# A change to a kernel

A Trainium2 kernel in raw Bass. Each change is traced through the code before it is run; then its result is given, and at the end why.

## The inputs

From the reference program:

~~~python
kernel_name = 'mk_seq_postln_d1_jaxref_r4_eff9ad'
_drawn_inputs = setup_inputs
def setup_inputs(seed: int=0):
    np.random.seed(seed)
    _w = jnp.asarray
    def _L0_attn_setup():
        import jax, jax.numpy as jnp
        import numpy as np
        import math
        def _alibi_slopes(n_heads):
            def pow2(n):
                start = 2 ** (-2 ** (-(math.log2(n) - 3)))
                return [start ** i for i in range(n)]
            if math.log2(n_heads).is_integer():
                slopes = pow2(n_heads)
            else:
                closest = 2 ** math.floor(math.log2(n_heads))
                slopes = pow2(closest) + _alibi_slopes(2 * closest).tolist()[0::2][:n_heads - closest]
            return np.asarray(slopes, dtype=np.float32)
        key = jax.random.key(seed)
        ks = jax.random.split(key, 4)
        B, L, D = (2, 512, 256)
        s = 1.0 / math.sqrt(D)
        return {'x': jax.random.normal(ks[0], (B, L, D), jnp.float32), 'Wqkv': jax.random.normal(ks[1], (D, 3 * D), jnp.float32) * s, 'bqkv': jnp.zeros((3 * D,), jnp.float32), 'Wout': jax.random.normal(ks[2], (D, D), jnp.float32) * s, 'bout': jnp.zeros((D,), jnp.float32)}
    _L0_attn_in = _L0_attn_setup()
    def _L0_ffn_setup():
        import math
        import jax, jax.numpy as jnp
        import numpy as np
        NUM_EXPERTS = 8
        TOP_K = 2
        CAPACITY_FACTOR = 1.0
        B, S, H, I = (4, 512, 256, 1024)
        key = jax.random.key(seed)
        k_x, k_rw, k_wi, k_wo = jax.random.split(key, 4)
        x = jax.random.normal(k_x, (B, S, H), dtype=jnp.float32)
        lim = math.sqrt(6.0 / (H + NUM_EXPERTS))
        router_w = jax.random.uniform(k_rw, (NUM_EXPERTS, H), minval=-lim, maxval=lim, dtype=jnp.float32)
        router_b = jnp.zeros((NUM_EXPERTS,), dtype=jnp.float32)
        experts_inter = jax.random.normal(k_wi, (NUM_EXPERTS - 1, H, I), dtype=jnp.float32) / math.sqrt(H)
        experts_out = jax.random.normal(k_wo, (NUM_EXPERTS - 1, I, H), dtype=jnp.float32) / math.sqrt(I)
        return {'x': x, 'router_w': router_w, 'router_b': router_b, 'experts_inter': experts_inter, 'experts_out': experts_out}
    _L0_ffn_in = _L0_ffn_setup()
    _d = {'L0_attn_x': _L0_attn_in['x'], 'L0_attn_Wqkv': _L0_attn_in['Wqkv'], 'L0_attn_bqkv': _L0_attn_in['bqkv'], 'L0_attn_Wout': _L0_attn_in['Wout'], 'L0_attn_bout': _L0_attn_in['bout'], 'L0_ffn_router_w': _L0_ffn_in['router_w'], 'L0_ffn_router_b': _L0_ffn_in['router_b'], 'L0_ffn_experts_inter': _L0_ffn_in['experts_inter'], 'L0_ffn_experts_out': _L0_ffn_in['experts_out']}
    _x0 = _d['L0_attn_x']
    _d['L0_attn_x'] = jax.random.normal(jax.random.fold_in(jax.random.key(seed), 1), (2, 2048, 256), dtype=_x0.dtype)
    del _x0
    return _d
def setup_inputs(seed=0):
    import zlib
    import numpy as np
    out = dict(_drawn_inputs(seed))
    spreads = {'L0_attn_bqkv': (0.0, 0.1), 'L0_attn_bout': (0.0, 0.1), 'L0_ffn_router_b': (0.0, 0.1)}
    factors = {}
    for name, (base, spread) in spreads.items():
        noise = np.random.default_rng([zlib.crc32(name.encode()), seed]).standard_normal(out[name].shape)
        drawn = base * np.exp(spread * noise) if base else spread * noise
        out[name] = jnp.asarray(drawn.astype(out[name].dtype))
    for name, factor in factors.items():
        out[name] = (out[name] * factor).astype(out[name].dtype)
    return out
~~~

## The kernel

This version passes the check below. Parts that the changes do not touch are left out, as marked.

~~~python
import concourse.bass as bass
from concourse import mybir
from contextlib import ExitStack
import itertools
import math
F32 = mybir.dt.float32
BF16 = mybir.dt.bfloat16
I32 = mybir.dt.int32
ALU = mybir.AluOpType
ACT = mybir.ActivationFunctionType
AX = mybir.AxisListType
B, L, D, H = 2, 2048, 256, 16
HD = D // H
T = B * L
E, EX, F = 8, 7, 1024
# ... lines 16 to 18 left out
CH = 512
NCH = T // CH
TPC = CH // P
NT = T // P
KB = L // P
QG = L // CH
PAIRS = 6
Q_PARTS = ((0, 3), (1, 2), (2, 1))
K_PARTS = (3, 2, 1)
ROW_M = PAIRS * HD
ROW_POS = ROW_M + 3
POS = 12
ROWS = ROW_POS + POS
RIGHT, LEFT, DIAG = range(3)
SLOT_BANKS = 3
TILES = KB * QG
# ... lines 35 to 39 left out
STACKS = 3
ST = CAP // P
LOT_PLACE, LOT_TILE, LOT_TAKEN, LOT_W = 0, 1, 2, 3
LOT = 6
PICKS = 2
# ... lines 45 to 50 stand in the diff
def reach(h):
    return math.ceil(GONE / slope(h) / 16) * 16
WIDTH = SLOT_BANKS * CH
GROUPS = 4
def band_plan(h):
    chunks, at = [[]], 0
    for kb in range(KB):
        k0 = kb * P
        a, end = max(0, k0 - reach(h)), min(L, k0 + P + reach(h))
        while a < end:
            z = min(end, a + WIDTH - at)
# ... lines 62 to 66 left out
            if z < end or at == WIDTH:
                chunks.append([])
                at = 0
            a = z
    return [c for c in chunks if c]
def own_column(piece):
    kb, a, z, at = piece
    return at + kb * P - a if a <= kb * P < z else None
def score_cuts(piece):
    kb, a, z, at = piece
# ... lines 77 to 81 left out
def value_runs(piece):
    kb, a, z, at = piece
# ... lines 84 to 101 left out
ITEMS = [(b, h) for b in range(B) for heavy in range(H // 2, H) for h in (heavy, heavy - H // 2)]
PLANS = [band_plan(h) for h in range(H)]
CHAIN = [(n, r) for n, (b, h) in enumerate(ITEMS) for r in range(len(PLANS[h]))]
FIRST = [CHAIN.index((n, 0)) for n in range(len(ITEMS))]
LAST = [c - 1 for c in FIRST[1:]] + [len(CHAIN) - 1]
# ... lines 107 to 135 left out
def stack_rows(ver):
    return (RIGHT, ROW_POS) if ver == DIAG else (ver, ROWS)
def chunk_tiles(ch):
    return [(n // QG, n % QG) for n in range(ch * SLOT_BANKS, min((ch + 1) * SLOT_BANKS, TILES))]
def blocks_done(ch):
    return min((ch + 1) * SLOT_BANKS, TILES) // QG if ch >= 0 else 0
def ring_user_before(b, ch):
    if ch >= RING:
# ... lines 144 to 149 stand in the diff
    load(t["w_out"][:, :, :], wout.rearrange("(k p) n -> p k n", p=P))
    for s in range(TPC):
        load(t["b_out"][:, s, :], bout.rearrange("(a n) -> a n", a=1).broadcast_to([P, D]))
        load(t["router_bias"][:, s, :], router_b.rearrange("(a n) -> a n", a=1).broadcast_to([P, E]))
    for k in range(2):
        load(t["router_wT"][:, k, :], router_w[:, k * P:(k + 1) * P].rearrange("e p -> p e"),
             allow_slow_non_contiguous=True)
def load_expert(sp, t, w1_dram, w2_dram, e, par):
    one = slice(e, e + 1) if isinstance(e, int) else bass.ds(e, 1)
    sp.dma_start(t["w1"][par][:, :, :], w1_dram[one, :, :].rearrange("e (k p) n -> p (e k) n", p=P))\
# ... lines 160 to 167 stand in the diff
        def sem(name):
            return ctx.enter_context(nc.semaphore(name))
        xin = [sb(f"xin{p}", [P, TPC, D], F32) for p in range(2)]
        xT = [sb(f"xT{p}", [P, 2, CH], F32) for p in range(2)]
# ... lines 172 to 174 left out
        split = [sb(f"split{m}", [P, 3, CH], BF16) for m in range(4)]
        rest = [sb(f"rest{m}", [P, CH], F32) for m in range(4)]
# ... lines 177 to 180 left out
        xT_a = sem("xT_evacuated_by_act")
        xT_v = sem("xT_evacuated_by_dve")
        qk_mm = sem("qk_mm")
        hi_done = sem("hi_part_done")
# ... lines 185 to 191 stand in the diff
        heads_of = sb("heads_of_rows", [P, 2, H], BF16)
        norm_max = sb("norm_max", [H, 2, NCH], F32)
        top_norm = sb("top_norm", [H, 2, B], F32)
# ... lines 195 to 205 stand in the diff
        n_done = sem("norm_done")
# ... lines 207 to 215 stand in the diff
        blank_done = sem("blank_done")
        blank_out = sem("blank_out")
        dist_done = sem("dist_done")
        block = ctx.enter_context(nc.Block())
        @block.sync
        def _(sp):
            sp.dma_start(nslope[:, :], slopes).then_inc(slopes_in, 16)
            sp.dma_start(w[:, :, :], wqkv.rearrange("(k p) n -> p k n", p=P)).then_inc(w_in, 16)
            sp.dma_start(bcol[:, :], bqkv[0:2 * D].rearrange("(m p) -> p m", p=P),
                         allow_slow_non_contiguous=True).then_inc(w_in, 16)
            for r in range(2):
                sp.dma_start(bv[:, r, :], bqkv[2 * D:3 * D].rearrange("(a n) -> a n", a=1).broadcast_to([P, D]))\
                  .then_inc(w_in, 16)
            sp.wait_ge(blank_done, 1)
# ... lines 230 to 248 stand in the diff
            pe.sem_inc(xT_mm, 4)
            pe.sem_inc(v_mm, 4)
            pe.sem_inc(n_mm, 2)
            pe.wait_ge(t["ident_done"], 2)
# ... lines 253 to 261 left out
            def qk(i, par):
                pe.wait_ge(xT_a, i * 2 + par + 2)
                pe.wait_ge(xT_v, i * 2 + par + 2)
                for m in range(4):
                    pe.wait_ge(rest_done, i * 8 + par * 4 + m + 1)
                    if m >= 2:
                        pe.wait_ge(n_done, i * 4 + par * 2 + m - 1)
# ... lines 269 to 281 left out
            def norms(i, par):
                for side in range(2):
                    pe.wait_ge(rest_done, i * 8 + par * 4 + side + 7)
                    for m in range(2):
                        pe.wait_ge(sq_done, i * 8 + par * 4 + side * 2 + m + 5)
                        mm = pe.matmul(ps[0:H, 4 + side, :], heads_of[:, m, :], square[side * 2 + m][:, :],
# ... lines 288 to 294 stand in the diff
                    transposes(i + par, 1 - par)
                    norms(i, par)
            last = NCH // 2 - 1
            qk(last, 0)
            v_product(last, 0)
            transposes(last, 1)
            norms(last, 0)
# ... lines 302 to 308 stand in the diff
            act.sem_inc(xT_a, 1)
            act.sem_inc(sq_done, 4)
            def hi(i, par, m):
                act.wait_ge(qk_mm, i * 8 + par * 4 + m + 1)
                act.wait_ge(parts_out[m], (i * 2 + par) * 48 + 48)
                act.wait_ge(sq_done, i * 8 + par * 4 + m + 1)
                act.activation(split[m][:, 0, :], ps[:, 2 + m, :], ACT.Identity, bias=bcol[:, m:m + 1])\
                   .then_inc(hi_done, 1)
            def mid(i, par, m):
                act.wait_ge(rest_done, i * 8 + par * 4 + m + 5)
                act.activation(split[m][:, 1, :], rest[m][:, :], ACT.Copy).then_inc(mid_done, 1)
            def load_x(c, par):
                act.dma_start(xin[par][:, :, :], x[bass.ds(c * TPC, TPC), :, :].rearrange("t p n -> p t n"))\
                   .then_inc(x_in[par], 16)
            def chunk(i, par, more):
                act.wait_ge(xT_mm, i * 4 + par * 2 + 5)
                act.wait_ge(v_mm, i * 4 + par * 2 + 2)
                act.activation(xT[par][:, 0, :], ps[:, 0, :], ACT.Copy).then_inc(xT_a, 1)
                hi(i, par, 0)
                if more:
                    act.wait_ge(xT_mm, i * 4 + par * 2 + 6)
                    load_x(i * 2 + (par + 2), par)
                for m in range(1, 4):
                    hi(i, par, m)
                    mid(i, par, m - 1)
                mid(i, par, 3)
            for par in range(2):
                load_x(par, par)
            act.wait_ge(slopes_in, 16)
            act.wait_ge(dist_done, 3)
# ... lines 339 to 351 stand in the diff
            dve.sem_inc(rest_done, 4)
            dve.sem_inc(lo_done, 4)
            dve.sem_inc(v_done, 2)
            dve.sem_inc(n_done, 2)
            for m in range(4):
                dve.sem_inc(parts_out[m], 48)
            for b in range(B):
                dve.memset(t["v_heads"][b][:, :, HD:32], 1.0)
            dve.memset(blank[:, :, :], 0.0).then_inc(blank_done, 1)
            dve.wait_ge(dist_done, 2)
            dve.scalar_tensor_tensor(out=dist[:, :], in0=near[:, 0, :], scalar=-1.0, in1=near[:, 0, :],
                                     op0=ALU.mult, op1=ALU.max).then_inc(dist_done, 1)
            dve.wait_ge(w_in, 64)
            dve.tensor_scalar(w[:, :, 0:D], w[:, :, 0:D], HD ** -0.5, None, ALU.mult).then_inc(scaled, 1)
            dve.tensor_scalar(bcol[:, 0:2], bcol[:, 0:2], HD ** -0.5, None, ALU.mult).then_inc(scaled, 1)
            dve.wait_ge(scaled, 2)
            def take_rest(i, par, m):
                dve.wait_ge(hi_done, i * 8 + par * 4 + m + 1)
                dve.wait_ge(lo_done, i * 8 + par * 4 + m + 1)
# ... lines 371 to 373 left out
            def lo(i, par, m):
                dve.wait_ge(mid_done, i * 8 + par * 4 + m + 1)
                dve.tensor_tensor(split[m][:, 2, :], rest[m][:, :], split[m][:, 1, :], ALU.subtract)\
                   .then_inc(lo_done, 1)
            def evacuate(i, par):
                dve.wait_ge(xT_mm, i * 4 + par * 2 + 6)
                dve.wait_ge(v_mm, i * 4 + par * 2 + 2)
                dve.tensor_copy(xT[par][:, 1, :], ps[:, 1, :]).then_inc(xT_v, 1)
            def parts_and_v(i, par):
                take_rest(i, par, 0)
                for m in range(1, 4):
                    take_rest(i, par, m)
                    lo(i, par, m - 1)
                lo(i, par, 3)
                for pair in range(2):
                    dve.wait_ge(v_mm, i * 4 + par * 2 + pair + 5)
                    dve.tensor_tensor(t["v"][:, bass.ds((i * 2 + par) * TPC + pair * 2, 2), :],
                                      ps[:, 6 + pair, :].rearrange("p (s n) -> p s n", s=2), bv[:, :, :],
                                      ALU.add).then_inc(v_done, 1)
            def top_norms(n):
                for side in range(2):
# ... lines 395 to 437 stand in the diff
            pool.memset(ident[:, :], 0.0).then_inc(step, 1)
            pool.wait_ge(step, 1)
            pool.affine_select(out=ident[:, :], in_=ident[:, :], compare_op=ALU.not_equal, fill=1.0, base=0,
                               pattern=[[-1, P]], channel_multiplier=1).then_inc(step, 1)
# ... lines 442 to 444 left out
            pool.memset(zeros[:, :], 0.0).then_inc(of_done, 1)
            pool.memset(heads_of[:, :, :], 1.0).then_inc(of_done, 1)
            pool.wait_ge(of_done, 2)
            pool.affine_select(out=heads_of[:, :, :], in_=heads_of[:, :, :], compare_op=ALU.is_ge, fill=0.0, base=0,
                               pattern=[[P, 2], [-HD, H]], channel_multiplier=1).then_inc(of_done, 1)
            pool.wait_ge(of_done, 3)
# ... lines 451 to 463 stand in the diff
    with ExitStack() as ctx:
        def sb(name, shape, dt):
# ... lines 466 to 473 stand in the diff
        row_max = sb("row_max", [P, KB], F32)
        neg_max = sb("neg_max", [KB, P], F32)
        max_rest = sb("max_rest", [KB, P], F32)
        max_parts = sb("max_parts", [KB, 3, P], BF16)
        o_sb = [sb(f"o_sum{b}", [P, CH], F32) for b in range(B)]
# ... lines 479 to 485 stand in the diff
        max_step = sem("max_step")
        max_T = sem("max_T")
        max_ready = sem("max_ready")
        max_in = [sem(f"max_in{b}") for b in range(B)]
        vh_done = sem("vh_done")
        scored = sem("scored")
        expd = sem("expd")
# ... lines 493 to 497 left out
        o_step = sem("o_step")
        o_ready = sem("o_ready")
        hold = sem("attn_hold")
# ... lines 501 to 526 stand in the diff
                  .then_inc(x_in[c], 16)
        def store_heads(sp, h, b):
            for g in range(QG):
                sp.dma_start(heads_dram[b, bass.ds(h * HD, HD), g * CH:(g + 1) * CH],
                             o_out[b][32 * g:32 * g + HD, :]).then_inc(o_stored[b], 16)
        def divide(dve, item):
            dve.stream_shuffle(o_den[:, :], o_sb[0][:, :], [HD] * 32).then_inc(o_step, 1)
# ... lines 534 to 536 left out
        def banded_sync(sp):
            def store_turned_heads(n):
                b, h = ITEMS[n]
                sp.wait_ge(o_ready, n + 1)
                at = h * HD % P
                turned = heads[at:at + HD, h * HD // P, b * L:(b + 1) * L].rearrange("d (j g i) -> d g j i", g=GROUPS, i=P)
                for g in range(GROUPS):
# ... lines 544 to 558 stand in the diff
            for n in range(len(ITEMS) - STACKS, len(ITEMS)):
                store_turned_heads(n)
            sp.wait_ge(vh_done, len(ITEMS))
            load_rows(sp, 1)
            for buf in range(2):
                sp.wait_ge(o_stored[buf], 16 * GROUPS * (len(ITEMS) // 2))
        def banded_tensor(pe):
            def score(c):
                n, r = CHAIN[c]
                if r == 0:
                    pe.wait_ge(stack_in[n % STACKS], (n // STACKS + 1) * 16 * (LOADS + 1))
                if c >= 2:
                    pe.wait_ge(expd, c - 1)
                for piece in chunk_of(c):
                    kb = piece[0]
                    for ver, a, z, at in score_cuts(piece):
                        ver, rows = stack_rows(ver)
# ... lines 576 to 582 left out
                mm.then_inc(scored, 1)
# ... lines 584 to 612 left out
        def banded_scalar(act):
            for c in range(CHUNK_COUNT):
                act.wait_ge(scored, c + 1)
                if c >= RING:
                    act.wait_ge(pv_done, c - RING + 1)
                kb, a, z, at = chunk_of(c)[-1]
# ... lines 619 to 622 left out
        def near_blocks(eng, c, odd, done):
# ... lines 624 to 626 left out
            for at in own_blocks(c, odd):
                here = prob[:, c % RING, at:at + P]
                eng.tensor_tensor(here, here, near[:, h, :], ALU.mult).then_inc(done, 1)
        def banded_vector(dve):
            def take(n):
                dve.wait_ge(pv_done, LAST[n] + 1)
# ... lines 633 to 635 left out
            def spread(n):
# ... lines 637 to 639 left out
                dve.stream_shuffle(o_den[:, :], o_sb[n % 2][:, :], [HD] * 32).then_inc(o_step, 1)
            def invert(n, quarter):
                dve.wait_ge(o_step, n * (1 + QG) + 1)
                mine = slice(quarter * P, (quarter + 1) * P)
                dve.reciprocal(o_rec[:, mine], o_den[:, mine]).then_inc(o_step, 1)
            def scale(n):
                dve.wait_ge(o_step, (n + 1) * (1 + QG))
# ... lines 647 to 652 stand in the diff
                for n, step in steps:
                    if step == TAKE:
                        take(n)
                    elif step == SPREAD:
                        spread(n)
                    elif step == SCALE:
                        scale(n)
                    else:
                        invert(n, step - INVERT)
        def banded_gpsimd(pool):
            for c in range(CHUNK_COUNT):
                n, r = CHAIN[c]
                if r == 0:
                    b, h = ITEMS[n]
                    if n >= 2:
                        pool.wait_ge(pv_done, LAST[n - 2] + 1)
                    pool.tensor_copy(vh[n % 2][:, :, 0:HD], t["v"][:, b * KB:(b + 1) * KB, h * HD:(h + 1) * HD])\
# ... lines 670 to 679 stand in the diff
                                     max_parts[:, part, :]).then_inc(max_in[b], 16)
                    sp.wait_ge(o_ready, h * 2 + b + 1)
                    store_heads(sp, h, b)
            for b in range(B):
                sp.wait_ge(o_stored[b], 64 * (H + 1))
            sp.wait_ge(vh_done, 2 * H + 2)
            for b in range(B):
                load_rows(sp, b)
                sp.dma_start(heads[:, :, b * L:(b + 1) * L], heads_dram[b, :, :].rearrange("(k p) n -> p k n", p=P))\
                  .then_inc(heads_in, 16)
            sp.wait_ge(heads_in, 32)
        def general_tensor(pe):
            pe.sem_inc(scored, 2 * CHUNKS)
# ... lines 693 to 699 stand in the diff
                        if u >= 3:
                            pe.wait_ge(unit_done, h * (4 * KB) + b * 2 * KB + u - 2)
                        for bank in range(2):
                            k0 = half * 1024 + bank * CH
                            cuts = sorted({k0, k0 + CH, *(c for c in (i * P, i * P + P) if k0 < c < k0 + CH)})
                            for a, z in zip(cuts, cuts[1:]):
                                ver = RIGHT if z <= i * P else LEFT if a >= i * P + P else DIAG
                                ver, rows = stack_rows(ver)
                                mm = pe.matmul(ps[:, 2 * (u % 3) + bank, a - k0:z - k0],
                                               q_st[b][0:rows, i * P:(i + 1) * P], k_st[b][0:rows, ver, a:z],
# ... lines 710 to 715 left out
                    def score(ch):
                        if ch >= 2:
                            pe.wait_ge(expd, h * (2 * CHUNKS) + (b + 2) * CHUNKS + ch - 1)
                        for n, (kb, g) in enumerate(chunk_tiles(ch)):
# ... lines 720 to 722 left out
                            for a, z in zip(cuts, cuts[1:]):
                                ver = LEFT if z <= k0 else RIGHT if a >= k0 + P else DIAG
                                ver, rows = stack_rows(ver)
                                mm = pe.matmul(ps[:, bank, a - q0:z - q0], k_st[b][0:rows, ver, k0:k0 + P],
                                               q_st[b][0:rows, a:z], start=True, stop=True)
                        mm.then_inc(scored, 1)
                    def pv(kb):
                        if kb == 0:
                            pe.wait_ge(o_read, h * 2 + b + 1)
                        last = (QG * kb + QG - 1) // SLOT_BANKS
                        pe.wait_ge(expd, h * (2 * CHUNKS) + (b + 2) * CHUNKS + last + 1)
# ... lines 734 to 747 left out
        def general_scalar(act):
            act.sem_inc(expd, 2 * CHUNKS)
            with act.Fori(0, H) as h:
                for b in range(B):
                    for ch in range(CHUNKS):
                        act.wait_ge(scored, h * (2 * CHUNKS) + (b + 2) * CHUNKS + ch + 1)
# ... lines 754 to 761 left out
        def general_vector(dve):
            dve.sem_inc(o_read, 2)
            for b in range(B):
                dve.sem_inc(o_stored[b], 64)
            with dve.Fori(0, H) as h:
                for b in range(B):
                    for u in range(2 * KB):
                        i, half = divmod(u, 2)
                        dve.wait_ge(unit_mm, h * (4 * KB) + b * 2 * KB + u + 1)
                        if i * P // 1024 == half:
                            bank, a = divmod(i * P - half * 1024, CH)
                            here = ps[:, 2 * (u % 3) + bank, a:a + P]
                            dve.scalar_tensor_tensor(out=here, in0=dist[:, :], scalar=nslope[:, bass.ds(h, 1)],
                                                     in1=here, op0=ALU.mult, op1=ALU.add).then_inc(unit_bias, 1)
# ... lines 776 to 780 left out
                    step = h * 10 + b * 5
# ... lines 782 to 860 left out
def route_phase(nc, t, w1_dram, w2_dram, x1_dram, acc_dram, ps):
    with ExitStack() as ctx:
        def sb(name, shape, dt):
            return ctx.enter_context(nc.sbuf_tensor(name, shape, dt))
        def sem(name):
            return ctx.enter_context(nc.semaphore(name))
# ... lines 867 to 869 left out
        shape = [P, NT, E]
# ... lines 871 to 875 left out
        shift = [sb(f"shift_rows{p}", [P, TPC], F32) for p in range(2)]
# ... lines 877 to 892 left out
        rest = sb("weight_rest", shape, F32)
# ... lines 894 to 921 left out
        shift_done = sem("shift_rows_done")
# ... lines 923 to 928 left out
        step = sem("route_step")
# ... lines 930 to 1030 left out
            def root(n):
                act.wait_ge(mv_done, (n + 1) * TPC)
                if n >= 2:
                    act.wait_ge(rs_done, n - 1)
                act.activation(sd[n % 2][:, :], mv[n % 2][:, :, 1], ACT.Sqrt, bias=eps[:, 0:1]).then_inc(sd_done, 1)
# ... lines 1036 to 1041 left out
            def evacuate(n):
                if n >= 2:
                    act.wait_ge(lg_mm, n - 1)
                for k in range(2):
                    act.wait_ge(x1_mm, n * 2 + k + 1)
                    act.activation(x1T[n % 2][:, k, :], ps[:, 4 + k, :], ACT.Copy).then_inc(x1_done, 1)
# ... lines 1048 to 1233 left out
def expert_phase(nc, t, w1_dram, w2_dram, x1_rows, acc_dram, acc_rows, out, ps):
    with ExitStack() as ctx:
        def sb(name, shape, dt):
            return ctx.enter_context(nc.sbuf_tensor(name, shape, dt))
        def sem(name):
            return ctx.enter_context(nc.semaphore(name))
# ... lines 1240 to 1256 left out
        hold = sem("expert_hold")
# ... lines 1258 to 1263 left out
        with nc.Block() as block:
# ... lines 1265 to 1316 left out
            def _(dve):
# ... lines 1318 to 1320 left out
                def expert(e, par):
                    one = slice(e, e + 1) if isinstance(e, int) else bass.ds(e, 1)
# ... lines 1323 to 1334 left out
            def _(pool):
                def gather(e, par):
                    one = slice(e, e + 1) if isinstance(e, int) else bass.ds(e, 1)
# ... lines 1338 to 1347 left out
                def add(e, par):
# ... lines 1349 to 1371 left out
        shift = [sb(f"minus_mean_rstd{p}", [P, TPC], F32) for p in range(2)]
# ... lines 1373 to 1378 left out
        shift_done = sem("minus_mean_rstd_done")
# ... lines 1380 to 1383 left out
        with nc.Block() as block:
# ... lines 1385 to 1393 left out
            def _(act):
                act.wait_ge(eps_done, 1)
                def root(n):
                    act.wait_ge(mv_done, n * 4 + 4)
                    act.wait_ge(rs_done, n + 1)
                    act.activation(sd[:, :], mv[:, :, 1], ACT.Sqrt, bias=eps[:, 0:1]).then_inc(sd_done, 1)
                def normalise(n, q):
                    act.wait_ge(shift_done, n + 1)
                    for s in range(TPC):
                        rows = one_tile(n, s)
# ... lines 1404 to 1406 left out
                    act.dma_start(out[bass.ds(n * TPC, TPC), :, :].rearrange("t p n -> p t n"),
                                  sums[:, bass.ds(n * TPC, TPC), :]).then_inc(stored, 16)
# ... lines 1409 to 1418 left out
                act.wait_ge(stored, 16 * NCH)
            @block.vector
            def _(dve):
                dve.sem_inc(rs_done, 1)
                dve.sem_inc(ln_done, 2 * TPC)
                for q in range(4):
                    dve.sem_inc(a_in[q], 16)
                dve.memset(eps[:, :], EPS).then_inc(eps_done, 1)
                with dve.Fori(0, NCH // 4) as i:
                    for q in range(4):
# ... lines 1429 to 1433 left out
                        dve.sem_inc(hold, 1)
# ... lines 1435 to 1440 left out
                        dve.scalar_tensor_tensor(out=shift[q % 2][:, :], in0=mv[:, :, 0], scalar=-1.0,
                                                 in1=rstd[q % 2][:, :], op0=ALU.mult, op1=ALU.mult)\
                           .then_inc(shift_done, 1)
                        dve.wait_ge(shift_done, n + 1)
def build(nc, x, wqkv, bqkv, wout, bout, router_w, router_b, w1, w2, q_pos, k_pos, slopes, out):
    def dram(name, shape, dt):
        return nc.dram_tensor(name, shape, dt, kind="Internal").ap()
    q_pos, k_pos = q_pos.bitcast(BF16), k_pos.bitcast(BF16)
    parts_dram = dram("qk_parts", (2, H, 3, HD, T), BF16)
    shift_dram = dram("shift_rows", (B, H, 3, CH), BF16)
    heads_dram = dram("head_outputs", (B, D, L), F32)
    x1 = dram("x1_rows", (T + CAP, D), F32)
    x1_dram = x1.rearrange("(t p) n -> t p n", p=P)
    acc = dram("token_sums", (T + CAP, D), F32)
    acc_dram = acc.rearrange("(t p) n -> t p n", p=P)
    x_t = x.rearrange("b (t p) n -> (b t) p n", p=P)
    out_t = out.rearrange("b (t p) n -> (b t) p n", p=P)
    with ExitStack() as ctx:
        t = {
            "bounded": ctx.enter_context(nc.sbuf_tensor("bounded", [1, 1], I32)),
            "ident": ctx.enter_context(nc.sbuf_tensor("ident", [P, P], F32)),
            "token_ids": ctx.enter_context(nc.sbuf_tensor("token_ids", [P, P], I32)),
            "beyond": ctx.enter_context(nc.sbuf_tensor("beyond", [P, ST], F32)),
            "slot_weight": ctx.enter_context(nc.sbuf_tensor("slot_weight", [P, EX, ST], F32)),
            "slot_token": ctx.enter_context(nc.sbuf_tensor("slot_token", [P, EX, ST], I32)),
            "w_out": ctx.enter_context(nc.sbuf_tensor("w_out", [P, 2, D], F32)),
            "b_out": ctx.enter_context(nc.sbuf_tensor("b_out", [P, TPC, D], F32)),
            "router_wT": ctx.enter_context(nc.sbuf_tensor("router_wT", [P, 2, E], F32)),
            "router_bias": ctx.enter_context(nc.sbuf_tensor("router_bias", [P, TPC, E], F32)),
            "route_w_in": ctx.enter_context(nc.semaphore("route_w_in")),
            "ident_done": ctx.enter_context(nc.semaphore("ident_done")),
        }
        ps = ctx.enter_context(nc.psum_tensor("ps", [P, 8, 512], F32))
        t["v"] = ctx.enter_context(nc.sbuf_tensor("v", [P, NT, D], F32))
        t["heads"] = ctx.enter_context(nc.sbuf_tensor("heads", [P, 2, T], F32))
        t["x_in"] = [ctx.enter_context(nc.semaphore(f"x_rows_in{c}")) for c in range(NCH)]
# ... lines 1477 to 1485 stand in the diff
        t["expert_w_in"] = [ctx.enter_context(nc.semaphore(f"expert_w_in{p}")) for p in range(2)]
        route_phase(nc, t, w1, w2, x1_dram, acc_dram, ps)
        expert_phase(nc, t, w1, w2, x1, acc_dram, acc, out_t, ps)
_INS = ["L0_attn_x", "L0_attn_Wqkv", "L0_attn_bqkv", "L0_attn_Wout", "L0_attn_bout",
# ... lines 1490 to 1497 left out
def shape_constants():
    import numpy as np
    start = 2 ** (-2 ** (-(np.log2(H) - 3)))
    slopes = np.asarray([start ** i for i in range(H)], np.float32)
    parts, rest = [], slopes.copy()
    for _ in range(3):
        parts.append(bf16_value(bf16_bits(rest)))
        rest = rest - parts[-1]
    pos = np.arange(L)
    hi, lo = (pos // P) * P, pos % P
    q_pos = np.zeros((H, 3 + POS, L), np.float32)
    k_pos = np.zeros((H, 2, 3 + POS, L), np.float32)
    for p in range(3):
        for r, (part, of_query) in enumerate([(hi, True), (hi, False), (lo, True), (lo, False)]):
            row = 3 + 4 * p + r
# ... lines 1513 to 1536 left out
~~~

## The check

Each version is built for the chip and then run in the instruction-level simulator with its race detector on. The run must end, and the outputs must be finite and agree with the reference within bounds. A version can fail by a data race, a semaphore race, a deadlock, NaN or inf, wrong values, a read of memory that it has not written, or a refusal by the build. The simulator fills memory that was never written with NaN and refuses most reads of bytes that still belong to an earlier tile.

## Change 1, to the kernel above

~~~diff
--- before.py
+++ after.py
@@ -45,6 +45,8 @@
 HIT_TILES = 8
 HIT_SLOTS = 4
 LIMIT = 32.0
+BOUND_STEPS = 3
+SHIFT_AT = QG
 GONE = 104.0
 def slope(h):
     return 2.0 ** (-h / 2)
@@ -144,6 +146,46 @@
         return b, ch - RING
     last = max(c for c in range(CHUNKS) if c % RING == ch % RING)
     return b - 1, last
+LOADS = (1 + 3) + (1 + 3)
+def load_stacks(sp, t, parts_dram, q_pos, k_pos, h, b, k, q_row):
+    q_st, k_st, stack_in = t["q_stack"][k], t["k_stack"][k], t["stack_in"][k]
+    head = slice(h, h + 1) if isinstance(h, int) else bass.ds(h, 1)
+    cols = slice(b * L, (b + 1) * L)
+    row = 0
+    for part, times in Q_PARTS:
+        sp.dma_start(q_st[row:row + times * HD, :],
+                     parts_dram[0, head, part, :, cols].broadcast_to([times, HD, L])).then_inc(stack_in, 16)
+        row += times * HD
+    sp.dma_start(q_st[q_row:ROWS, :], q_pos[head, q_row - ROW_M:, :].rearrange("h r n -> (h r) n"))\
+      .then_inc(stack_in, 16)
+    row = 0
+    for parts in K_PARTS:
+        rows = parts * HD
+        sp.dma_start(k_st[row:row + rows, :, :],
+                     parts_dram[1, head, 0:parts, :, cols].rearrange("h p d n -> (p d) h n")
+                     .broadcast_to([rows, 2, L])).then_inc(stack_in, 16)
+        row += rows
+    sp.dma_start(k_st[ROW_M:ROWS, :, :], k_pos[head, :, :, :].rearrange("h v r n -> (h r) v n"))\
+      .then_inc(stack_in, 16)
+def load_shift_rows(sp, t, shift_dram, h, b, k):
+    sp.dma_start(t["q_stack"][k][ROW_M:ROW_POS, :].rearrange("r (g n) -> r g n", g=QG),
+                 shift_dram[b, h:h + 1, :, :].rearrange("h r n -> r h n").broadcast_to([3, QG, CH]))\
+      .then_inc(t["stack_in"][k], 16)
+def widen_shift(dve, t, b, at):
+    shift, rest, parts, wide = t["shift"], t["shift_rest"], t["shift_parts"], t["shift_wide"]
+    step, one = t["shift_step"], slice(b, b + 1)
+    dve.tensor_copy(parts[:, 0, one], shift[:, one]).then_inc(step, 1)
+    dve.wait_ge(step, at + 1)
+    dve.tensor_tensor(rest[:, one], shift[:, one], parts[:, 0, one], ALU.subtract).then_inc(step, 1)
+    dve.wait_ge(step, at + 2)
+    dve.tensor_copy(parts[:, 1, one], rest[:, one]).then_inc(step, 1)
+    dve.wait_ge(step, at + 3)
+    dve.tensor_tensor(parts[:, 2, one], rest[:, one], parts[:, 1, one], ALU.subtract).then_inc(step, 1)
+    dve.wait_ge(step, at + 4)
+    for part in range(3):
+        ins = dve.tensor_tensor(wide[:, b, part, :], t["shift_zeros"][:, :],
+                                parts[:, part, one].broadcast_to([H, CH]), ALU.add)
+    ins.then_inc(t["shift_done"], 1)
 def load_route_weights(sp, t, wout, bout, router_w, router_b):
     def load(dst, src, **kind):
         sp.dma_start(dst, src, **kind).then_inc(t["route_w_in"], 16)
@@ -160,8 +202,8 @@
       .then_inc(t["expert_w_in"][par], 16)
     sp.dma_start(t["w2"][par][:, :, :], w2_dram[one, :, :].rearrange("e (k p) n -> p (e k) n", p=P))\
       .then_inc(t["expert_w_in"][par], 16)
-def project_phase(nc, t, x, wqkv, bqkv, wout, bout, router_w, router_b, slopes, parts_dram, shift_dram,
-                  x1_dram, acc_dram, ps):
+def project_phase(nc, t, x, wqkv, bqkv, wout, bout, router_w, router_b, slopes, q_pos, k_pos, parts_dram,
+                  shift_dram, x1_dram, acc_dram, ps):
     with ExitStack() as ctx:
         def sb(name, shape, dt):
             return ctx.enter_context(nc.sbuf_tensor(name, shape, dt))
@@ -185,7 +227,7 @@
         rest_done = sem("rest_done")
         mid_done = sem("mid_part_done")
         lo_done = sem("lo_part_done")
-        parts_out = [sem(f"parts_out{m}") for m in range(4)]
+        parts_out = t["parts_out"]
         v_mm = sem("v_mm")
         v_done = sem("v_done")
         square = [sb(f"square{m}", [P, CH], BF16) for m in range(4)]
@@ -195,11 +237,8 @@
         bound = sb("bound", [H, B], F32)
         worst = sb("worst", [H, 1], F32)
         okay = sb("okay", [1, 1], F32)
-        shift = sb("shift", [H, B], F32)
-        shift_rest = sb("shift_rest", [H, B], F32)
-        shift_p = sb("shift_parts", [H, 3, B], BF16)
-        shift_w = sb("shift_wide", [H, B, 3, CH], BF16)
-        zeros = sb("zeros", [H, CH], BF16)
+        product = sb("norm_product", [H, B], F32)
+        shift, shift_w, zeros = t["shift"], t["shift_wide"], t["shift_zeros"]
         of_done = sem("heads_of_done")
         sq_done = sem("square_done")
         n_mm = sem("norm_mm")
@@ -207,9 +246,7 @@
         b_step = sem("bound_step")
         b_sqrt = sem("bound_sqrt")
         b_T = sem("bound_T")
-        shift_done = sem("shift_done")
-        shift_out = sem("shift_out")
-        hold = sem("project_hold")
+        shift_done, shift_out = t["shift_done"], t["shift_out"]
         dist, nslope, near = t["distance"], t["minus_slopes"], t["near_bias"]
         slopes_in = sem("slopes_in")
         blank = sb("blank", [P, ST, D], F32)
@@ -230,19 +267,26 @@
             for rows in (x1_dram, acc_dram):
                 sp.dma_start(rows[NT:NT + ST, :, :].rearrange("t p n -> p t n"), blank[:, :, :]).then_inc(blank_out, 16)
             load_route_weights(sp, t, wout, bout, router_w, router_b)
-            with sp.Fori(0, NCH // 2) as i:
-                for par in range(2):
+            for n in range(NCH):
+                for m in range(4):
+                    sp.wait_ge(lo_done, n * 4 + m + 5)
+                    for part in range(3):
+                        sp.dma_start(parts_dram[m // 2, (m % 2) * 8:(m % 2) * 8 + 8, part, :, n * CH:(n + 1) * CH],
+                                     split[m][:, part, :]).then_inc(parts_out[m], 16)
+                if n == QG - 1:
                     for m in range(4):
-                        sp.wait_ge(lo_done, i * 8 + par * 4 + m + 5)
-                        for part in range(3):
-                            sp.dma_start(parts_dram[m // 2, (m % 2) * 8:(m % 2) * 8 + 8, part, :,
-                                                    bass.ds((i * 2 + par) * CH, CH)],
-                                         split[m][:, part, :]).then_inc(parts_out[m], 16)
-            for m in range(4):
-                sp.wait_ge(parts_out[m], 48 * (NCH + 1))
-            sp.wait_ge(shift_done, 1)
-            sp.dma_start(shift_dram.rearrange("b h r n -> h b r n"), shift_w[:, :, :, :]).then_inc(shift_out, 16)
-            sp.wait_ge(shift_out, 16)
+                        sp.wait_ge(parts_out[m], 48 * (QG + 1))
+                    for k in range(STACKS):
+                        b, h = ITEMS[k]
+                        load_stacks(sp, t, parts_dram, q_pos, k_pos, h, b, k, ROW_POS)
+                if n == SHIFT_AT + 1:
+                    sp.wait_ge(shift_done, 1)
+                    sp.dma_start(shift_dram[0, :, :, :].rearrange("h r n -> h r n"), shift_w[:, 0, :, :])\
+                      .then_inc(shift_out, 16)
+                    sp.wait_ge(shift_out, 16)
+                    for k in range(STACKS):
+                        b, h = ITEMS[k]
+                        load_shift_rows(sp, t, shift_dram, h, b, k)
             sp.wait_ge(blank_out, 32)
         @block.tensor
         def _(pe):
@@ -288,7 +332,7 @@
                                        start=(m == 0), stop=(m == 1))
                     mm.then_inc(n_mm, 1)
             transposes(0, 0)
-            with pe.Fori(0, NCH // 2 - 1) as i:
+            for i in range(NCH // 2 - 1):
                 for par in range(2):
                     qk(i, par)
                     v_product(i, par)
@@ -302,7 +346,7 @@
             qk(last, 1)
             v_product(last, 1)
             norms(last, 1)
-            pe.wait_ge(b_step, 4)
+            pe.wait_ge(b_step, BOUND_STEPS * B + 1)
             pe.transpose(ps[0:1, 0, 0:H], worst[:, :], t["ident"][0:H, 0:H]).then_inc(b_T, 1)
         @block.scalar
         def _(act):
@@ -339,13 +383,14 @@
             for h in range(H):
                 act.activation(near[:, h, :], dist[:, :], ACT.Exp, scale=nslope[:, h:h + 1])
             act.wait_ge(scaled, 2)
-            with act.Fori(0, NCH // 2 - 1) as i:
-                for par in range(2):
-                    chunk(i, par, True)
-            for par in range(2):
-                chunk(NCH // 2 - 1, par, False)
-            act.wait_ge(b_step, 2)
-            act.activation(bound[:, :], shift_rest[:, :], ACT.Sqrt).then_inc(b_sqrt, 1)
+            def root(b):
+                act.wait_ge(b_step, b * BOUND_STEPS + 2)
+                act.activation(bound[:, b:b + 1], product[:, b:b + 1], ACT.Sqrt).then_inc(b_sqrt, 1)
+            for n in range(NCH):
+                chunk(n // 2, n % 2, n < NCH - 2)
+                if n == SHIFT_AT:
+                    root(0)
+            root(1)
         @block.vector
         def _(dve):
             dve.sem_inc(xT_v, 1)
@@ -395,43 +440,38 @@
                     dve.wait_ge(n_mm, n * 2 + side + 3)
                     dve.tensor_reduce(norm_max[:, side, bass.ds(n, 1)], ps[0:H, 4 + side, :], AX.X,
                                       ALU.max).then_inc(n_done, 1)
-            evacuate(0, 0)
-            parts_and_v(0, 0)
-            evacuate(0, 1)
-            top_norms(0)
-            parts_and_v(0, 1)
-            with dve.Fori(1, NCH // 2) as i:
-                for par in range(2):
-                    evacuate(i, par)
-                    top_norms(i * 2 + (par - 1))
-                    parts_and_v(i, par)
+            def norm_product(b):
+                last = (b + 1) * QG
+                dve.wait_ge(n_done, 2 * last + 2)
+                dve.tensor_reduce(top_norm[:, :, b:b + 1], norm_max[:, :, b * QG:last].rearrange("h s (b c) -> h s b c", b=1),
+                                  AX.X, ALU.max).then_inc(b_step, 1)
+                dve.wait_ge(b_step, b * BOUND_STEPS + 1)
+                dve.tensor_tensor(product[:, b:b + 1], top_norm[:, 0, b:b + 1], top_norm[:, 1, b:b + 1], ALU.mult)\
+                   .then_inc(b_step, 1)
+            def minus_bound(b):
+                dve.wait_ge(b_sqrt, b + 1)
+                dve.tensor_scalar(shift[:, b:b + 1], bound[:, b:b + 1], -1.02, None, ALU.mult).then_inc(b_step, 1)
+                dve.wait_ge(b_step, (b + 1) * BOUND_STEPS)
+            for n in range(NCH):
+                i, par = divmod(n, 2)
+                evacuate(i, par)
+                if n >= 1:
+                    top_norms(n - 1)
+                if n == QG:
+                    norm_product(0)
+                parts_and_v(i, par)
+                if n == SHIFT_AT:
+                    minus_bound(0)
+                    widen_shift(dve, t, 0, 0)
             top_norms(NCH - 1)
-            dve.wait_ge(n_done, 2 * NCH + 2)
-            dve.tensor_reduce(top_norm[:, :, :], norm_max[:, :, :].rearrange("h s (b c) -> h s b c", b=B), AX.X,
-                              ALU.max).then_inc(b_step, 1)
-            dve.wait_ge(b_step, 1)
-            dve.tensor_tensor(shift_rest[:, :], top_norm[:, 0, :], top_norm[:, 1, :], ALU.mult).then_inc(b_step, 1)
-            dve.wait_ge(b_sqrt, 1)
-            dve.tensor_scalar(shift[:, :], bound[:, :], -1.02, None, ALU.mult).then_inc(b_step, 1)
-            dve.wait_ge(b_step, 3)
+            norm_product(1)
+            minus_bound(1)
             dve.tensor_reduce(worst[:, :], shift[:, :], AX.X, ALU.min).then_inc(b_step, 1)
             dve.wait_ge(b_T, 1)
             dve.tensor_reduce(okay[:, :], ps[0:1, 0, 0:H], AX.X, ALU.min).then_inc(b_step, 1)
-            dve.wait_ge(b_step, 5)
+            dve.wait_ge(b_step, B * BOUND_STEPS + 2)
             dve.tensor_scalar(t["bounded"][:, :], okay[:, :], -LIMIT / 2, None, ALU.is_ge).then_inc(b_step, 1)
-            dve.tensor_copy(shift_p[:, 0, :], shift[:, :]).then_inc(b_step, 1)
-            dve.wait_ge(b_step, 7)
-            dve.tensor_tensor(shift_rest[:, :], shift[:, :], shift_p[:, 0, :], ALU.subtract).then_inc(b_step, 1)
-            dve.wait_ge(b_step, 8)
-            dve.tensor_copy(shift_p[:, 1, :], shift_rest[:, :]).then_inc(b_step, 1)
-            dve.wait_ge(b_step, 9)
-            dve.tensor_tensor(shift_p[:, 2, :], shift_rest[:, :], shift_p[:, 1, :], ALU.subtract).then_inc(b_step, 1)
-            dve.wait_ge(b_step, 10)
-            for b in range(B):
-                for part in range(3):
-                    ins = dve.tensor_tensor(shift_w[:, b, part, :], zeros[:, :],
-                                            shift_p[:, part, b:b + 1].broadcast_to([H, CH]), ALU.add)
-            ins.then_inc(shift_done, 1)
+            dve.wait_ge(b_step, B * BOUND_STEPS + 3)
         @block.gpsimd
         def _(pool):
             ident, step = t["ident"], t["ident_done"]
@@ -451,13 +491,11 @@
             pool.affine_select(out=heads_of[:, :, :], in_=heads_of[:, :, :], compare_op=ALU.is_ge, fill=0.0,
                                base=HD - 1, pattern=[[-P, 2], [HD, H]], channel_multiplier=-1).then_inc(of_done, 1)
             pool.wait_ge(of_done, 4)
-            with pool.Fori(0, NCH // 2) as i:
+            for i in range(NCH // 2):
                 for par in range(2):
                     for m in range(4):
                         pool.wait_ge(hi_done, i * 8 + par * 4 + m + 1)
-                        pool.sem_inc(hold, 1)
                         pool.wait_ge(n_mm, i * 4 + par * 2 + m // 2 + 1)
-                        pool.sem_inc(hold, 1)
                         pool.tensor_tensor(square[m][:, :], split[m][:, 0, :], split[m][:, 0, :], ALU.mult)\
                             .then_inc(sq_done, 1)
 def attention_phase(nc, t, x, parts_dram, shift_dram, heads_dram, q_pos, k_pos, ps):
@@ -466,8 +504,7 @@
             return ctx.enter_context(nc.sbuf_tensor(name, shape, dt))
         def sem(name):
             return ctx.enter_context(nc.semaphore(name))
-        q_st = [sb(f"q_stack{k}", [ROWS, L], BF16) for k in range(STACKS)]
-        k_st = [sb(f"k_stack{k}", [ROWS, 2, L], BF16) for k in range(STACKS)]
+        q_st, k_st, stack_in = t["q_stack"], t["k_stack"], t["stack_in"]
         prob = sb("prob", [P, RING, SLOT_BANKS * CH], F32)
         vh, dist, nslope, near = (t[name] for name in ("v_heads", "distance", "minus_slopes", "near_bias"))
         unit_max = sb("unit_max", [P, KB, 2], F32)
@@ -479,7 +516,6 @@
         o_den = sb("o_den", [P, CH], F32)
         o_rec = sb("o_rec", [P, CH], F32)
         o_out = [sb(f"o_out{b}", [P, CH], F32) for b in range(B)]
-        stack_in = [sem(f"stack_in{k}") for k in range(STACKS)]
         unit_mm = sem("unit_mm")
         unit_bias = sem("unit_bias")
         unit_done = sem("unit_done")
@@ -501,26 +537,6 @@
         o_stored = [sem(f"o_stored{b}") for b in range(B)]
         heads, x_in = t["heads"], t["x_in"]
         heads_in = sem("heads_in")
-        LOADS = (1 + 3) + (1 + 3)
-        def load_stacks(sp, h, b, buf, q_row):
-            head = slice(h, h + 1) if isinstance(h, int) else bass.ds(h, 1)
-            cols = slice(b * L, (b + 1) * L)
-            row = 0
-            for part, times in Q_PARTS:
-                sp.dma_start(q_st[buf][row:row + times * HD, :],
-                             parts_dram[0, head, part, :, cols].broadcast_to([times, HD, L])).then_inc(stack_in[buf], 16)
-                row += times * HD
-            sp.dma_start(q_st[buf][q_row:ROWS, :], q_pos[head, q_row - ROW_M:, :].rearrange("h r n -> (h r) n"))\
-              .then_inc(stack_in[buf], 16)
-            row = 0
-            for parts in K_PARTS:
-                rows = parts * HD
-                sp.dma_start(k_st[buf][row:row + rows, :, :],
-                             parts_dram[1, head, 0:parts, :, cols].rearrange("h p d n -> (p d) h n")
-                             .broadcast_to([rows, 2, L])).then_inc(stack_in[buf], 16)
-                row += rows
-            sp.dma_start(k_st[buf][ROW_M:ROWS, :, :], k_pos[head, :, :, :].rearrange("h v r n -> (h r) v n"))\
-              .then_inc(stack_in[buf], 16)
         def load_rows(sp, b):
             for c in range(b * QG, (b + 1) * QG):
                 sp.dma_start(t["v"][:, c * TPC:(c + 1) * TPC, :], x[c * TPC:(c + 1) * TPC, :, :].rearrange("t p n -> p t n"))\
@@ -544,15 +560,21 @@
                     sp.dma_start(turned[:, g, :, :], o_out[n % 2][32 * g:32 * g + HD, :].rearrange("d (j i) -> d j i", i=P))\
                       .then_inc(o_stored[n % 2], 16)
             for n, (b, h) in enumerate(ITEMS):
+                if n < STACKS:
+                    continue
                 k = n % STACKS
-                if n >= STACKS:
-                    sp.wait_ge(scored, LAST[n - STACKS] + 1)
-                load_stacks(sp, h, b, k, ROW_POS)
-                sp.dma_start(q_st[k][ROW_M:ROW_POS, :].rearrange("r (g n) -> r g n", g=QG),
-                             shift_dram[b, h:h + 1, :, :].rearrange("h r n -> r h n").broadcast_to([3, QG, CH]))\
-                  .then_inc(stack_in[k], 16)
-                if n >= STACKS:
-                    store_turned_heads(n - STACKS)
+                if (b, h) == ITEMS[H]:
+                    for m in range(4):
+                        sp.wait_ge(t["parts_out"][m], 48 * (NCH + 1))
+                    sp.wait_ge(t["shift_out"], 32)
+                sp.wait_ge(scored, LAST[n - STACKS] + 1)
+                load_stacks(sp, t, parts_dram, q_pos, k_pos, h, b, k, ROW_POS)
+                load_shift_rows(sp, t, shift_dram, h, b, k)
+                if n == STACKS:
+                    sp.wait_ge(t["shift_done"], 2)
+                    sp.dma_start(shift_dram[1, :, :, :].rearrange("h r n -> h r n"), t["shift_wide"][:, 1, :, :])\
+                      .then_inc(t["shift_out"], 16)
+                store_turned_heads(n - STACKS)
                 if n == H + STACKS:
                     sp.wait_ge(vh_done, H)
                     load_rows(sp, 0)
@@ -647,6 +669,7 @@
                 if n >= 2:
                     dve.wait_ge(o_stored[n % 2], 16 * GROUPS * (n // 2))
                 dve.tensor_tensor(o_out[n % 2][:, :], o_sb[n % 2][:, :], o_rec[:, :], ALU.mult).then_inc(o_ready, 1)
+            widen_shift(dve, t, 1, 4)
             for slot, steps in enumerate(DIVIDE):
                 if slot < CHUNK_COUNT:
                     near_blocks(dve, slot, 0, diag_even)
@@ -670,10 +693,14 @@
                         .then_inc(vh_done, 1)
                 near_blocks(pool, c, 1, diag_odd)
         def general_sync(sp):
+            for m in range(4):
+                sp.wait_ge(t["parts_out"][m], 48 * (NCH + 1))
+            for k in range(STACKS):
+                sp.wait_ge(stack_in[k], 16 * (LOADS + 1))
             with sp.Fori(0, H) as h:
                 for b in range(B):
                     sp.wait_ge(scored, h * (2 * CHUNKS) + (b + 1) * CHUNKS)
-                    load_stacks(sp, h, b, b, ROW_M)
+                    load_stacks(sp, t, parts_dram, q_pos, k_pos, h, b, b, ROW_M)
                     sp.wait_ge(max_ready, h * 2 + b + 1)
                     for part in range(3):
                         sp.dma_start(q_st[b][ROW_M + part:ROW_M + part + 1, :].rearrange("r (t n) -> r t n", t=KB),
@@ -693,7 +720,7 @@
             pe.sem_inc(pv_done, 2 * KB)
             with pe.Fori(0, H) as h:
                 for b in range(B):
-                    pe.wait_ge(stack_in[b], h * (16 * LOADS) + 16 * LOADS)
+                    pe.wait_ge(stack_in[b], h * (16 * LOADS) + 16 * LOADS + 16 * (LOADS + 1))
                     pe.wait_ge(expd, h * (2 * CHUNKS) + (b + 2) * CHUNKS)
                     for u in range(2 * KB):
                         i, half = divmod(u, 2)
@@ -1477,9 +1504,18 @@
         with ExitStack() as v_life:
             for name, shape in (("distance", [P, P]), ("minus_slopes", [P, H]), ("near_bias", [P, H, P])):
                 t[name] = v_life.enter_context(nc.sbuf_tensor(name, shape, F32))
+            t["q_stack"] = [v_life.enter_context(nc.sbuf_tensor(f"q_stack{k}", [ROWS, L], BF16)) for k in range(STACKS)]
+            t["k_stack"] = [v_life.enter_context(nc.sbuf_tensor(f"k_stack{k}", [ROWS, 2, L], BF16)) for k in range(STACKS)]
+            t["stack_in"] = [v_life.enter_context(nc.semaphore(f"stack_in{k}")) for k in range(STACKS)]
+            t["parts_out"] = [v_life.enter_context(nc.semaphore(f"parts_out{m}")) for m in range(4)]
+            for name, shape, dt in (("shift", [H, B], F32), ("shift_rest", [H, B], F32), ("shift_parts", [H, 3, B], BF16),
+                                    ("shift_wide", [H, B, 3, CH], BF16), ("shift_zeros", [H, CH], BF16)):
+                t[name] = v_life.enter_context(nc.sbuf_tensor(name, shape, dt))
+            for name in ("shift_step", "shift_done", "shift_out"):
+                t[name] = v_life.enter_context(nc.semaphore(name))
             t["v_heads"] = [v_life.enter_context(nc.sbuf_tensor(f"v_head{b}", [P, KB, 32], F32)) for b in range(B)]
-            project_phase(nc, t, x_t, wqkv, bqkv, wout, bout, router_w, router_b, slopes, parts_dram,
-                          shift_dram, x1_dram, acc_dram, ps)
+            project_phase(nc, t, x_t, wqkv, bqkv, wout, bout, router_w, router_b, slopes, q_pos, k_pos,
+                          parts_dram, shift_dram, x1_dram, acc_dram, ps)
             attention_phase(nc, t, x_t, parts_dram, shift_dram, heads_dram, q_pos, k_pos, ps)
         t["w1"] = [ctx.enter_context(nc.sbuf_tensor(f"w1_{p}", [P, 2, F], F32)) for p in range(2)]
         t["w2"] = [ctx.enter_context(nc.sbuf_tensor(f"w2_{p}", [P, F // P, D], F32)) for p in range(2)]
~~~

### Trace

1. The hunks, in order.
- Constants `BOUND_STEPS = 3`, `SHIFT_AT = QG` = 2048/512 = 4.
- `LOADS`, `load_stacks`, `load_shift_rows` and `widen_shift` become module functions using `t["q_stack"]`, `t["k_stack"]`, `t["stack_in"]`, `t["shift*"]`.
- `project_phase` takes `q_pos, k_pos`; `parts_out`, `shift`, `shift_wide`, `shift_zeros`, `shift_done`, `shift_out` come from `t`; `product` is new, `hold` goes.
- Project SP: loop unrolled over 8 chunks; stack loads at n=3, shift rows at n=5; the closing waits on `parts_out` are removed.
- PE, ACT, DVE, Pool: unrolled; the bound is formed per batch; `b_step` renumbered.
- Attention: stacks from `t`; banded SP skips items 0 to 2, waits at item 16, stores the second shift; DVE widens batch 1; general path offsets `stack_in` by 144.
- `build` allocates the stacks, shift tiles and semaphores in `v_life`.

2. `b_step` counts. `norm_product(0)` raises it to 1, waits 1, raises to 2. `root(0)` waits `b * BOUND_STEPS + 2` = 2. `minus_bound(0)` raises to 3 and waits 3. Batch 1 gives 4, 5, `root(1)` waits 5, then 6. `worst` makes 7; PE waits `BOUND_STEPS * B + 1` = 7. `okay` makes 8, wait 8; `bounded` makes 9, wait 9. All agree.

3. Is `norm_max` complete when read? `n_done` starts at 2 and gains 2 per chunk. At n=4 `top_norms(3)` brings it to 10, and `norm_product(0)` waits 2*4+2 = 10. For batch 1 it is 18 against 18. The view `norm_max[:, :, 0:4]` with b=1 is [16,2,1,4], reducing into [16,2,1]. Closed by the wait.

4. Could the engines block at n=4? DVE runs `norm_product(0)` before `parts_and_v(4)`, then waits `b_sqrt` 1. ACT issues `root(0)` after chunk 4, whose `mid` steps need only the `rest_done` from that same `parts_and_v(4)`. `top_norms(3)` needs PE's `norms(3)`, issued after `transposes` of chunk 4, before `qk` of chunk 4. SP at n=5 issues chunk 5's stores, then waits `shift_done` 1, supplied by DVE after chunk 4. ACT's chunk 6 `hi` waits `parts_out` 6*48+48 = 336, met by chunk 5's stores already issued. No cycle.

5. Stack loads at n=3. SP waits `parts_out[m]` for 48*(4+1) = 240: the initial 48 plus chunks 0 to 3, with no later store issued. Items 0, 1, 2 are (0,8), (0,0), (0,9), all batch 0, columns 0:2048, just those chunks. Later stores write columns from 2048 on. `load_stacks` gives 3+1+3+1 = 8 increments and the shift row 1, so 9*16 = 144, which PE's `score` awaits for n<3. The shift rows follow `sp.wait_ge(shift_out, 16)`, so `shift_dram[0]` has landed.

6. `widen_shift`. Batch 0 uses `at` 0 and steps 1 to 4; batch 1 uses 4 and steps 5 to 8, each waited. `shift_zeros` is written by Pool through `zeros`; Pool waits `of_done` before its squares, PE's norms wait `sq_done`, and DVE waits `n_mm`, so the memset precedes the read. `shift_done` becomes 2 in `banded_vector`, and SP at item 3 waits for 2, then stores `shift_dram[1]`. Item 16 waits `shift_out` 32 before reading it. `shift_wide` lives in `v_life`, so that late store reads live bytes.

7. Batch 1 parts. At n=16, `(b, h) == ITEMS[H]`, SP waits `parts_out` 48*9 = 432, all eight chunks, before loading batch 1. The DRAM read is ordered.

8. What else did the removed project waits guard? The old SP ended with `sp.wait_ge(parts_out[m], 48 * (NCH + 1))`. The new loop issues at n=7 `sp.dma_start(parts_dram[...], split[m][:, part, :]).then_inc(parts_out[m], 16)` and then only awaits `blank_out` 32. ACT's chunk 7 waits `parts_out` 7*48+48 = 384, which covers chunks through 6. So the twelve stores of chunk 7 have no completion wait in the project block. Their source, `split`, is still `sb(f"split{m}", [P, 3, CH], BF16)` on `project_phase`'s own `ExitStack`, freed when the phase returns.

9. Do attention tensors take those bytes? Both phases allocate above the same `v_life` tensors. Project places `xin` (2*4096) and `xT` (2*4096) first, 16384 bytes, then lines left out that presumably include `w` (6144) and `bv` (2048), then `split`, 4*3072 = 12288 bytes; that places `split` near 24.6 KB to 36.9 KB. Attention places `prob`, RING*6144 bytes, then the small tiles, then `o_sb`, `o_den`, `o_rec`, `o_out`, together about 12 KB more. RING is left out; with 4 slots `prob` ends near 24.6 KB and `o_sb`/`o_den`/`o_rec`/`o_out` fall across `split`; with more slots `prob` itself does. A reuse of some of `split` follows unless the ring is very small.

10. Does any wait order chunk 7's stores before those attention writes? ACT's exponentials wait `scored` and `pv_done`; PE's scores wait `stack_in`, raised by DMAs issued at n=3 and n=5. DVE's `take(0)` waits `pv_done`. The DMAs for item 3 are issued by SP later on the same queue, but the Trainium skill's DMA page says completion is not FIFO per issuing engine and that the completion semaphore is the ordering available. The first wait on 432 is at item 16, long after `prob` and `o_sb` are first written. The barrier at a block's end is of engines; whether it also waits for outstanding DMAs is not printed. The old explicit waits, and the kept `blank_out` wait whose source is likewise local, point to it not doing so. The read of `split` and the write by ACT or DVE are then unordered.

11. Remaining places. The general path waits 432 and 144, and its PE wait adds 144 to h*128+128; eight loads per head match. Removal of `pool.sem_inc(hold, 1)` leaves two plain waits with constant values, as ACT's `hi` has. Unrolled `bass.ds` with plain integers already occurs in `load_x(par, par)`. Space: stacks add 3*4096+3*8192 = 36864 bytes in project; the visible total with `v` and `heads` at 32768 each comes to roughly 186 KB, below 208 KiB.

12. Weighing: counts, bounds and values close. The one open fault is chunk 7's DMA read of `split` after its bytes are released, against attention's `prob` or output-tile writes. Values would probably survive on timing, since the stores are short, but a race detector judges order. Doubt remains over the hidden layout and the block's end. The forecast is a data race.

Verdict before the run: it fails with a data race (chance of passing: 36 in 100).

### Result

The version failed with a data race.

~~~text
RaceCondition: Single-core race (core 0)
WRITE(prob) without proper synchronization with prior op READ(split0) that updates parts_out0 to 400, but this WRITE only waited on parts_out0 >= 384. The prior op is SDMA packets on HWDGE queue of SP (qSPDynamicHW) engines 0,1,2,3,4,5,6,7 (#130 on engine 0).
Prior Instruction I-218 :  SP DMACopy wait:S[lo_part_done]>=33 out=[dt.bfloat16@qk_parts_set+3584:[[196608, 8], [4096, 16], [1, 512]]] in=[dt.bfloat16@split0_set:[[1536, 128], [1, 1], [1, 512]]] queue=qSPDynamicHW mode=Copy oob_is_err=True cce_op=AluOpType.bypass single_packet=False ant_dge_precooked=False  update:S[parts_out0]+=16
Current Instruction I-15491 : ACT Activation wait:S[scored]>=5 out=[dt.float32@prob_set+6144:[[12288, 128], [1, 1536]]] in=[dt.float32@ps_set:[[4096, 128], [1, 1536]], 0, 1, 0] func=ActivationFunctionType.Exp  update:S[expd]++1
~~~

## Trying a fix

Steps 8 to 10 found it: `parts_out0` reaches 400 at the first store of chunk 7, beyond ACT's 384. Write offset 6144 is `prob` slot 4 of eight (12288/1536). A full wait before the project block ends covers all four `split` tiles.

~~~diff
--- before.py
+++ after.py
@@ -288,4 +288,6 @@
                         b, h = ITEMS[k]
                         load_shift_rows(sp, t, shift_dram, h, b, k)
+            for m in range(4):
+                sp.wait_ge(parts_out[m], 48 * (NCH + 1))
             sp.wait_ge(blank_out, 32)
         @block.tensor
~~~

Each `parts_out` semaphore ends at 48 + 8*48 = 432, so the wait can be met and no later increment exists. SP reaches the block's end only after `split` has been read, as in the original. The early stack loads and the later batch 1 work stay. No space is added. The remaining risk is a fault later in attention that this race hid; the printed counts show none. Chance of passing: 87 in 100.

The patched version passed the check.

The run confirms that the full wait before the project block's end removes the race and that nothing behind it fails the check; the patched version was not run on a chip. The patch cures the fault and keeps the early stack loads. It gives up the overlap of chunk 7's last stores with the start of attention. The 432 waits at item 16 and in `general_sync` are now redundant, though harmless.

## Why change 1 failed

The deciding rule is from the DMA page of the Trainium skill: a DMA's end is known from its full semaphore count, not from an intermediate value. Before the change, the project phase's SP waited for all its stores after its loop, so `split` had been read before the phase released it. The rule holds on a chip, so the overwrite is a real hazard there; whether timing spares it is not run.

The trace in hindsight. The forecast was right, by the real cause, and step 8 decided it. Steps 9 and 10 rested on what is not printed: the `RING` value and what the block's end waits for. The message settles both: RING is 8, so `prob` itself covers `split`, and the checker finds no ordering from the block's end. Step 9's estimate that `split` starts at about 24.6 KB agrees with slot 4 starting at 4*6144 = 24576 bytes. Step 11's 186 KB includes unprinted sizes; the build was accepted. Step 12's remark that values would probably survive is not run. The trace named no second fault, and the patched version showed none.

To carry over. When a change moves a DMA completion wait out of a phase to a later consumer of the destination, check the source too: if its buffer is released at the end of the phase, the last stores' completion must still be ordered before the first engine write that reuses those bytes, as by a wait for their full count. The end of the phase is one place for it.
